# A change to a kernel

A Trainium2 kernel in raw Bass. Each change is traced through the code before it is run; then its result is given, and at the end why.

## The reference

~~~python
import numpy as np
import jax
import jax.numpy as jnp
def _softmax(x, axis=-1):
    return jax.nn.softmax(x, axis=axis)
def _gelu(x):
    return jax.nn.gelu(x, approximate=True)
def _silu(x):
    return jax.nn.silu(x)
def _sigmoid(x):
    return jax.nn.sigmoid(x)
def _layernorm(x, axis=-1, eps=1e-05):
    m = jnp.mean(x, axis=axis, keepdims=True)
    v = jnp.var(x, axis=axis, keepdims=True)
    return (x - m) / jnp.sqrt(v + eps)
def _scatter_add(tgt, idx, src, axis=0):
    return tgt.at[idx].add(src)
def _segment_sum(src, seg, n):
    return jax.ops.segment_sum(src, seg, n)
kernel_name = 'mk_gnn_preln_d1_gnn_r64_7d6331'
def setup_inputs(seed: int=0):
    np.random.seed(seed)
    _w = jnp.asarray
    def _rec_inputs():
        import jax
        import jax.numpy as jnp
        _gk = jax.random.key(seed)
        x = -0.000202 + 1 * jax.random.normal(jax.random.fold_in(_gk, 1), (100000, 128), jnp.float32)
        src = jax.random.randint(jax.random.fold_in(_gk, 2), (25000,), 0, 100000, jnp.int32)
        dst = jnp.minimum((100000 * jax.random.uniform(jax.random.fold_in(_gk, 3), (25000,)) ** 2.0).astype(jnp.int32), 99999)
        _o = jnp.argsort(dst, stable=True)
        src = src[_o]
        dst = dst[_o]
        edge_attr_20 = -8.62073e-06 + 0.999901 * jax.random.normal(jax.random.fold_in(_gk, 12), (25000, 20), jnp.float32)
        edge_weight = jax.random.uniform(jax.random.fold_in(_gk, 13), (25000,), jnp.float32, 0.0, 0.999999)
        return (x, src, dst, edge_attr_20, edge_weight)
    x, src, dst, edge_attr_20, edge_weight = _rec_inputs()
    def _L0_gnn_setup():
        import jax, jax.numpy as jnp
        import numpy as np
        N_ATOMS = 50000
        N_EDGES = 25000
        N_BASIS = 128
        N_RBF = 20
        N_FILT = 128
        LOG2 = float(np.log(2.0))
        def ssp(t):
            return jax.nn.softplus(t) - LOG2
        key = jax.random.key(seed)
        ks = jax.random.split(key, 12)
        s = lambda fan_in: 1.0 / np.sqrt(fan_in)
        return {'x': jax.random.normal(ks[0], (N_ATOMS, N_BASIS), dtype=jnp.float32), 'f_ij': jax.random.normal(ks[1], (N_EDGES, N_RBF), dtype=jnp.float32), 'rcut_ij': jax.random.uniform(ks[2], (N_EDGES,), dtype=jnp.float32), 'idx_i': jnp.sort(jax.random.randint(ks[3], (N_EDGES,), 0, N_ATOMS)), 'idx_j': jax.random.randint(ks[4], (N_EDGES,), 0, N_ATOMS), 'W_in2f': jax.random.normal(ks[5], (N_BASIS, N_FILT), dtype=jnp.float32) * s(N_BASIS), 'W_f1': jax.random.normal(ks[6], (N_RBF, N_FILT), dtype=jnp.float32) * s(N_RBF), 'b_f1': jnp.zeros((N_FILT,), dtype=jnp.float32), 'W_f2': jax.random.normal(ks[7], (N_FILT, N_FILT), dtype=jnp.float32) * s(N_FILT), 'b_f2': jnp.zeros((N_FILT,), dtype=jnp.float32), 'W_o1': jax.random.normal(ks[8], (N_FILT, N_BASIS), dtype=jnp.float32) * s(N_FILT), 'b_o1': jnp.zeros((N_BASIS,), dtype=jnp.float32), 'W_o2': jax.random.normal(ks[9], (N_BASIS, N_BASIS), dtype=jnp.float32) * s(N_BASIS), 'b_o2': jnp.zeros((N_BASIS,), dtype=jnp.float32)}
    _L0_gnn_all = _L0_gnn_setup()
    _L0_gnn_in = {k: v for k, v in _L0_gnn_all.items() if k in ('W_in2f', 'W_f1', 'b_f1', 'W_f2', 'b_f2', 'W_o1', 'b_o1', 'W_o2', 'b_o2')}
    del _L0_gnn_all
    return {'x': x, 'src': src, 'dst': dst, 'edge_attr_20': edge_attr_20, 'edge_weight': edge_weight, 'L0_gnn_W_in2f': _L0_gnn_in['W_in2f'], 'L0_gnn_W_f1': _L0_gnn_in['W_f1'], 'L0_gnn_b_f1': _L0_gnn_in['b_f1'], 'L0_gnn_W_f2': _L0_gnn_in['W_f2'], 'L0_gnn_b_f2': _L0_gnn_in['b_f2'], 'L0_gnn_W_o1': _L0_gnn_in['W_o1'], 'L0_gnn_b_o1': _L0_gnn_in['b_o1'], 'L0_gnn_W_o2': _L0_gnn_in['W_o2'], 'L0_gnn_b_o2': _L0_gnn_in['b_o2']}
def reference(x, src, dst, edge_attr_20, edge_weight, L0_gnn_W_in2f, L0_gnn_W_f1, L0_gnn_b_f1, L0_gnn_W_f2, L0_gnn_b_f2, L0_gnn_W_o1, L0_gnn_b_o1, L0_gnn_W_o2, L0_gnn_b_o2):
    import jax
    import jax.numpy as jnp
    def _L0_gnn_ref(x, f_ij, rcut_ij, idx_i, idx_j, W_in2f, W_f1, b_f1, W_f2, b_f2, W_o1, b_o1, W_o2, b_o2):
        import jax, jax.numpy as jnp
        import numpy as np
        N_ATOMS = 50000
        N_EDGES = 25000
        N_BASIS = 128
        N_RBF = 20
        N_FILT = 128
        LOG2 = float(np.log(2.0))
        def ssp(t):
            return jax.nn.softplus(t) - LOG2
        n_atoms = x.shape[0]
        h = x @ W_in2f
        Wij = ssp(f_ij @ W_f1 + b_f1) @ W_f2 + b_f2
        Wij = Wij * rcut_ij[:, None]
        x_ij = h[idx_j] * Wij
        agg = jax.ops.segment_sum(x_ij, idx_i, num_segments=n_atoms)
        out = ssp(agg @ W_o1 + b_o1) @ W_o2 + b_o2
        return out
    h = jnp.maximum(_layernorm(x, axis=-1), 0.0)
    x = x + _L0_gnn_ref(h, edge_attr_20, edge_weight, src, dst, L0_gnn_W_in2f, L0_gnn_W_f1, L0_gnn_b_f1, L0_gnn_W_f2, L0_gnn_b_f2, L0_gnn_W_o1, L0_gnn_b_o1, L0_gnn_W_o2, L0_gnn_b_o2)
    return x
_drawn_inputs = setup_inputs
def setup_inputs(seed=0):
    import zlib
    import numpy as np
    out = dict(_drawn_inputs(seed))
    spreads = {'L0_gnn_b_f1': (0.0, 0.8),
     'L0_gnn_b_f2': (0.0, 0.634),
     'L0_gnn_b_o1': (0.0, 0.1),
     'L0_gnn_b_o2': (0.0, 0.1)}
    factors = {}
    for name, (base, spread) in spreads.items():
        noise = np.random.default_rng([zlib.crc32(name.encode()), seed]).standard_normal(out[name].shape)
        drawn = base * np.exp(spread * noise) if base else spread * noise
        out[name] = jnp.asarray(drawn.astype(out[name].dtype))
    for name, factor in factors.items():
        out[name] = (out[name] * factor).astype(out[name].dtype)
    return out
~~~

## The kernel

This version passes the check below.

~~~python
import math
from contextlib import ExitStack
import concourse.bass as bass
from concourse import mybir
F32 = mybir.dt.float32
BF16 = mybir.dt.bfloat16
I32 = mybir.dt.int32
ALU = mybir.AluOpType
ACT = mybir.ActivationFunctionType
P = 128
NODES = 100000
EDGES = 25000
D = 128
RBF = 20
LN_EPS = 1e-5
LN2 = math.log(2.0)
EXP_CAP = 2.0**60
RSQRT_MAGIC = float(0x5F3759DF)
NEWTON = 3
TPC = 4
CHUNK = TPC * P
CHUNKS = -(-EDGES // CHUNK)
TILES = CHUNKS * TPC
GROUP = 7
GROUPS = CHUNKS // GROUP
GT = GROUP * TPC
TAIL = EDGES - (CHUNKS - 1) * CHUNK
ZROWS = 2048
ZBLOCKS = -(-NODES // ZROWS)
DUMP = ZBLOCKS * ZROWS
CLEAR_GROUPS = 1 + (ZBLOCKS - GROUP) // (2 * GROUP)
assert GROUP + 2 * GROUP * (CLEAR_GROUPS - 1) == ZBLOCKS
ROWS = 1024
RPP = ROWS // P
BLOCK = RPP * D
BLOCKS = -(-NODES // ROWS)
HALVES = 2 * BLOCKS
SLOTS = 7
LAG = 2
BGROUP = SLOTS
BGROUPS = BLOCKS // BGROUP
HGROUP = 2 * BGROUP
assert CHUNKS == GROUP * GROUPS and BLOCKS == BGROUP * BGROUPS and ROWS == 2 * TPC * P
def gnn_layer(nc, x, src, dst, edge_attr, edge_weight, w_in2f, w_f1, b_f1, w_f2, b_f2, w_o1, b_o1, w_o2, b_o2, out):
    agg = nc.dram_tensor("agg", (DUMP + CHUNK, D), F32, kind="Internal").ap()
    src_padded = nc.dram_tensor("src_padded", (CHUNKS, CHUNK), I32, kind="Internal").ap()
    with ExitStack() as ctx:
        def sb(name, shape, dt=F32):
            return ctx.enter_context(nc.sbuf_tensor(name, shape, dt))
        def ps(name):
            return ctx.enter_context(nc.psum_tensor(name, [P, CHUNK], F32))
        def sem(name):
            return ctx.enter_context(nc.semaphore(name))
        rows_io = sb("rows_io", [P, TILES * D])
        agg_in_sb = rows_io[:, 0 : SLOTS * BLOCK].rearrange("p (k f) -> p k f", k=SLOTS)
        x_sb = sb("x_sb", [P, SLOTS, BLOCK])
        feats = sb("feats", [P, CHUNKS, TPC * RBF])
        src_all = sb("src_all", [P, GROUP, CHUNK], I32)
        dst_idx = sb("dst_idx", [P, TILES], I32)
        agg_idx = sb("agg_idx", [P, TILES], I32)
        src_cols = sb("src_cols", [P, 2, TILES])
        weight = sb("weight", [P, TILES])
        dump_row = sb("dump_row", [P, TPC])
        dump_row_1 = sb("dump_row_1", [P, TPC])
        stats = sb("stats", [P, GT, 6])
        mean = sb("mean", [P, GT])
        per_edge = sb("per_edge", [P, 3, TPC + GT])
        src_now, src_less_dump, scale = (per_edge[:, i, :] for i in range(3))
        count = sb("count", [P, TPC])
        again = sb("again", [P, TPC])
        last = sb("last", [P, 2, TPC])
        last_before = sb("last_before", [P, 2, TPC])
        last_bf = sb("last_bf", [P, TPC], BF16)
        picked = sb("picked", [P, TPC])
        var = sb("var", [P, GT])
        ln_a = sb("ln_a", [P, GT])
        ln_b = sb("ln_b", [P, GT])
        rsq = sb("rsq", [P, GT])
        h = sb("h", [P, CHUNK])
        hT = sb("hT", [P, CHUNK])
        g = sb("g", [P, CHUNK])
        feat_in = sb("feat_in", [P, TPC * RBF])
        featT = sb("featT", [TPC * RBF, P])
        soft1 = sb("soft1", [P, CHUNK])
        act1 = sb("act1", [P, CHUNK])
        msg = sb("msg", [P, CHUNK])
        pairs = [sb(f"pairs{j}", [P, CHUNK - j * P]) for j in range(TPC)]
        aggT = [sb(f"aggT{k}", [P, CHUNK]) for k in range(2)]
        soft2 = [sb(f"soft2{k}", [P, CHUNK]) for k in range(2)]
        act2 = [sb(f"act2{k}", [P, CHUNK]) for k in range(2)]
        onward = [None, aggT[0][:, 0:P], aggT[0][:, P : 3 * P], aggT[1][:, 0 : 3 * P]]
        ident = sb("ident", [P, P])
        ident_bf = sb("ident_bf", [P, P], BF16)
        ones_bf = sb("ones_bf", [P, P], BF16)
        w_in = sb("w_in", [P, D])
        w1_at = sb("w1_at", [TPC * RBF, TPC, D])
        w2 = sb("w2", [P, D])
        wo1 = sb("wo1", [P, D])
        wo2 = sb("wo2", [P, D])
        half = sb("half", [P, 1])
        b1 = sb("b1", [P, 1])
        bo1 = sb("bo1", [P, 1])
        b1_ln2 = sb("b1_ln2", [P, 1])
        bo1_ln2 = sb("bo1_ln2", [P, 1])
        b2_rows = sb("b2_rows", [P, D])
        bo2_rows = sb("bo2_rows", [P, D])
        b2_bf = [sb(f"b2_bf{i}", [P, D], BF16) for i in range(3)]
        b2_parts = sb("b2_parts", [P, TPC, D], BF16)
        dst_rows = hT[:, :].bitcast(I32)
        dst_rows_f = g
        src_rows = act1[:, :].bitcast(I32)
        src_rows_f = soft1
        weight_rows = msg
        zeros = x_sb[:, 0:2, :]
        pair_mask = x_sb[:, 2, 0:CHUNK]
        dump_i = x_sb[:, 3, 0:TPC].bitcast(I32)
        bank = [ps(f"bank{k}") for k in range(6)]
        ps_mask = ps("ps_mask")
        ps_hT, ps_g, ps_a1, ps_w, ps_sum, ps_last = bank
        ps_fT = ps_hT[0 : TPC * RBF, 0:P]
        ps_aggT, ps_z2, ps_o = bank[0:2], bank[2:4], bank[4:6]
        seen = sem("seen")
        s_mine = sem("s_mine")
        s_init = sem("s_init")
        s_dst = sem("s_dst")
        s_src = sem("s_src")
        s_pad = sem("s_pad")
        s_wts = sem("s_wts")
        s_par = sem("s_par")
        s_bias = sem("s_bias")
        s_feat = sem("s_feat")
        s_zero = sem("s_zero")
        s_ident = sem("s_ident")
        s_iota = sem("s_iota")
        s_prep = sem("s_prep")
        s_pprep = sem("s_pprep")
        agg_done = sem("agg_done")
        gathered = [sem(f"gathered{c}") for c in range(GROUP)]
        scattered = [sem(f"scattered{j}") for j in range(TPC)]
        src_in = [sem(f"src_in{c}") for c in range(GROUP)]
        x_in = [sem(f"x_in{k}") for k in range(SLOTS)]
        agg_in = [sem(f"agg_in{k}") for k in range(SLOTS)]
        stored = [sem(f"stored{k}") for k in range(SLOTS)]
        bn_done = sem("bn_done")
        ln_step = sem("ln_step")
        h_done = sem("h_done")
        hT_ps = sem("hT_ps")
        hT_sb = sem("hT_sb")
        g_ps = sem("g_ps")
        g_sb = sem("g_sb")
        feat_sb = sem("feat_sb")
        fT_ps = sem("fT_ps")
        fT_sb = sem("fT_sb")
        a1_ps = sem("a1_ps")
        exp1 = sem("exp1")
        cap1 = sem("cap1")
        log1 = sem("log1")
        act1_sb = sem("act1_sb")
        w_ps = sem("w_ps")
        pairs_sb = sem("pairs_sb")
        last_sb = sem("last_sb")
        last_ps = sem("last_ps")
        onward_sb = sem("onward_sb")
        picked_sb = sem("picked_sb")
        chosen = sem("chosen")
        rows_set = sem("rows_set")
        msg_sb = sem("msg_sb")
        sum_ps = sem("sum_ps")
        msgs_ready = sem("msgs_ready")
        aggT_ps = sem("aggT_ps")
        aggT_sb = sem("aggT_sb")
        z2_ps = sem("z2_ps")
        exp2 = sem("exp2")
        cap2 = sem("cap2")
        log2 = sem("log2")
        act2_sb = sem("act2_sb")
        o_ps = sem("o_ps")
        added = sem("added")
        biased = sem("biased")
        block = ctx.enter_context(nc.Block())
        def tile_cols(t):
            return bass.ds(t * D, D)
        def block_rows(ap, m):
            at = min(m * ROWS, NODES - ROWS) if isinstance(m, int) else m * ROWS
            return ap[bass.ds(at, ROWS), :].rearrange("(p r) d -> p (r d)", p=P)
        full = CHUNKS - 1
        full_edges = full * CHUNK
        @block.sync
        def _(sp):
            def load_rows(tile, v, s):
                sp.dma_start(tile[0:full, :], v[0:full_edges].rearrange("(n i) -> n i", i=CHUNK)).then_inc(s, 16)
                sp.dma_start(tile[full:CHUNKS, 0:TAIL], v[full_edges:EDGES].rearrange("(n i) -> n i", n=1)).then_inc(s, 16)
            sp.wait_ge(s_init, 1)
            load_rows(dst_rows, dst, s_dst)
            sp.wait_ge(s_init, 2)
            load_rows(src_rows, src, s_src)
            sp.wait_ge(s_init, 3)
            load_rows(weight_rows, edge_weight, s_wts)
            for tile, v in ((b1, b_f1), (bo1, b_o1)):
                sp.dma_start(tile[:, :], v.rearrange("(p a) -> p a", a=1)).then_inc(s_bias, 16)
            for tile, v in ((b2_rows, b_f2), (bo2_rows, b_o2)):
                sp.dma_start(tile[:, :], v.rearrange("(a d) -> a d", a=1).to_broadcast([P, D])).then_inc(s_bias, 16)
            for tile, v in ((w_in, w_in2f), (w2, w_f2), (wo1, w_o1), (wo2, w_o2)):
                sp.dma_start(tile[:, :], v[:, :]).then_inc(s_par, 16)
            sp.wait_ge(s_init, 5)
            for i in range(TPC):
                sp.dma_start(w1_at[i * RBF : (i + 1) * RBF, i, :], w_f1[:, :]).then_inc(s_par, 16)
            by_quad = edge_attr[0:full_edges, :].rearrange("(n q i) k -> q n (i k)", q=P, i=TPC)
            sp.dma_start(feats[:, 0:full, :], by_quad).then_inc(s_feat, 16)
            sp.dma_start(feats[0 : TAIL // TPC, full, :], edge_attr[full_edges:EDGES, :].rearrange("(q i) k -> q (i k)", i=TPC)).then_inc(s_feat, 16)
            sp.wait_ge(s_prep, 4)
            sp.dma_start(src_padded[:, :], src_rows[0:CHUNKS, :]).then_inc(s_pad, 16)
            sp.wait_ge(s_pad, 16)
            def load_src(n, c):
                sp.dma_start(src_all[:, c, :], src_padded[bass.ds(n, 1), :].to_broadcast([P, CHUNK])).then_inc(src_in[c], 16)
            for c in range(GROUP):
                load_src(c, c)
            sp.wait_ge(s_init, 6)
            def clear(zb):
                sp.dma_start(agg[bass.ds(zb * ZROWS, ZROWS), :].rearrange("(p r) d -> p (r d)", p=P), zeros).then_inc(s_zero, 16)
            dump = agg[DUMP : DUMP + CHUNK, :].rearrange("(p r) d -> p (r d)", p=P)
            sp.dma_start(dump, x_sb[:, 0, 0:CHUNK]).then_inc(s_zero, 16)
            for zb in range(GROUP):
                clear(zb)
            def next_src(group, clears):
                for c in range(GROUP):
                    n = group * GROUP + c
                    sp.wait_ge(onward_sb, n - GROUP + 1)
                    load_src(n, c)
                    for i in range(clears):
                        clear(n * clears - GROUP * (clears - 1) + i)
            with sp.Fori(1, CLEAR_GROUPS) as group:
                next_src(group, 2)
            with sp.Fori(CLEAR_GROUPS, GROUPS) as group:
                next_src(group, 0)
            def load_x(m, k):
                sp.dma_start(x_sb[:, k, :], block_rows(x, m)).then_inc(x_in[k], 16)
            def load_agg(m, k):
                sp.dma_start(agg_in_sb[:, k, :], block_rows(agg, m)).then_inc(agg_in[k], 16)
            sp.wait_ge(s_zero, 16 * (ZBLOCKS + 1))
            sp.wait_ge(s_prep, 6)
            for m in range(SLOTS - LAG):
                load_x(m, m)
            sp.wait_ge(agg_done, 1)
            for m in range(SLOTS - LAG):
                load_agg(m, m)
            def turn(group, first=False, last=False):
                for k in range(BGROUP):
                    m = group * BGROUP + k
                    sp.wait_ge(added, 2 * m + 2)
                    if last and k == BGROUP - 1:
                        sp.wait_ge(stored[k - 1], 16 * BGROUPS)
                    sp.dma_start(block_rows(out, m), x_sb[:, k, :]).then_inc(stored[k], 16)
                    back = k - LAG
                    if back >= 0:
                        sp.wait_ge(stored[back], group * 16 + 16)
                    elif not first:
                        sp.wait_ge(stored[back % BGROUP], group * 16)
                    if not (last and back >= 0):
                        load_x(m + SLOTS - LAG, back % BGROUP)
                        load_agg(m + SLOTS - LAG, back % BGROUP)
            turn(0, first=True)
            with sp.Fori(1, BGROUPS - 1) as group:
                turn(group)
            turn(BGROUPS - 1, last=True)
            for k in range(BGROUP - LAG, BGROUP):
                sp.wait_ge(stored[k], 16 * BGROUPS)
        @block.gpsimd
        def _(gp):
            gp.memset(ident[:, :], 0.0).then_inc(s_ident, 1)
            gp.memset(pair_mask, 0.0).then_inc(s_ident, 1)
            gp.memset(ident_bf[:, :], 0.0).then_inc(s_ident, 1)
            gp.wait_ge(s_ident, 3)
            gp.affine_select(out=ident_bf[:, :], in_=ident_bf[:, :], compare_op=ALU.not_equal, fill=1.0, base=0, pattern=[[-1, P]], channel_multiplier=1).then_inc(s_ident, 1)
            gp.affine_select(out=ident[:, :], in_=ident[:, :], compare_op=ALU.not_equal, fill=1.0, base=0, pattern=[[-1, P]], channel_multiplier=1).then_inc(s_ident, 1)
            gp.affine_select(out=pair_mask, in_=pair_mask, compare_op=ALU.is_ge, fill=1.0, base=-1, pattern=[[-1, CHUNK]], channel_multiplier=1).then_inc(s_ident, 1)
            gp.iota(dump_i, pattern=[[P, TPC]], base=DUMP, channel_multiplier=1).then_inc(s_iota, 1)
            gp.memset(ones_bf[:, :], 1.0).then_inc(s_iota, 1)
            gp.wait_ge(s_prep, 2)
            for t in range(TILES):
                chunk = t // TPC
                c = chunk % GROUP
                if t % TPC == 0 and chunk >= GROUP:
                    gp.wait_ge(gathered[c], 16 * TPC * (chunk // GROUP))
                gp.indirect_dma_start(
                    rows_io[:, t * D : (t + 1) * D], None, x[:, :], bass.IndirectOffsetOnAxis(dst_idx[:, t : t + 1], 0)
                ).then_inc(gathered[c], 16)
            gp.wait_ge(s_zero, 16 * (ZBLOCKS + 1))
            for t in range(TILES):
                chunk, j = divmod(t, TPC)
                if j == 0:
                    gp.wait_ge(msgs_ready, chunk + 1)
                    gp.wait_ge(rows_set, chunk + 1)
                if chunk:
                    gp.wait_ge(scattered[j], 16 * chunk)
                gp.indirect_dma_start(
                    agg[:, :], bass.IndirectOffsetOnAxis(agg_idx[:, t : t + 1], 0), rows_io[:, t * D : (t + 1) * D], None, compute_op=ALU.add
                ).then_inc(scattered[j], 16)
            for j in range(TPC):
                gp.wait_ge(scattered[j], 16 * CHUNKS)
            gp.sem_inc(agg_done, 1)
            with gp.Fori(0, BGROUPS) as group:
                for k in range(BGROUP):
                    gp.wait_ge(x_in[k], group * 16 + 16)
                    rows = x_sb[:, k, :].rearrange("p (r d) -> p r d", d=D)
                    gp.tensor_tensor(rows, rows, bo2_rows[:, :].rearrange("p (a d) -> p a d", a=1).to_broadcast([P, RPP, D]), ALU.add).then_inc(biased, 1)
        @block.scalar
        def _(act):
            def copy_feats(n):
                act.activation(feat_in[:, :], feats[:, bass.ds(n, 1), :].rearrange("q n k -> q (n k)"), ACT.Copy).then_inc(feat_sb, 1)
            def evac_featT(n):
                act.wait_ge(fT_ps, n + 1)
                act.activation(featT[:, :], ps_fT, ACT.Copy).then_inc(fT_sb, 1)
            def exp_1(n):
                act.wait_ge(a1_ps, n + 1)
                act.activation(soft1[:, :], ps_a1[:, :], ACT.Exp, bias=b1[:, :]).then_inc(exp1, 1)
            def log_1(n):
                act.wait_ge(cap1, n + 1)
                act.activation(soft1[:, :], soft1[:, :], ACT.Ln, bias=half[:, :], scale=0.5).then_inc(log1, 1)
            def evac_hT(n):
                act.wait_ge(hT_ps, n + 1)
                act.activation(hT[:, :], ps_hT[:, :], ACT.Copy).then_inc(hT_sb, 1)
            def evac_g(n, first=False):
                if not first:
                    act.wait_ge(msg_sb, n)
                act.wait_ge(g_ps, n + 1)
                act.activation(g[:, :], ps_g[:, :], ACT.Copy).then_inc(g_sb, 1)
            def evac_sum(n):
                act.wait_ge(sum_ps, n + 1)
                act.sem_inc(seen, 1)
                act.activation(rows_io[:, bass.ds(n * CHUNK, CHUNK)], ps_sum[:, :], ACT.Copy).then_inc(msgs_ready, 1)
            def step(n, first=False, ahead=2):
                evac_hT(n)
                log_1(n)
                evac_g(n, first)
                if not first:
                    evac_sum(n - 1)
                if ahead >= 1:
                    evac_featT(n + 1)
                if ahead >= 2:
                    copy_feats(n + 2)
                if ahead >= 1:
                    exp_1(n + 1)
            act.preload_act_table_set("natural_log_exp_and_others")
            act.wait_ge(s_feat, 32)
            act.wait_ge(s_init, 7)
            act.wait_ge(s_bias, 64)
            copy_feats(0)
            evac_featT(0)
            copy_feats(1)
            exp_1(0)
            step(0, first=True)
            with act.Fori(1, CHUNKS - 2) as n:
                step(n)
            step(CHUNKS - 2, ahead=1)
            step(CHUNKS - 1, ahead=0)
            evac_sum(CHUNKS - 1)
            def half_block(b, u, out_of=3):
                if out_of & 4:
                    act.wait_ge(cap2, b - 1)
                    act.activation(soft2[u % 2][:, :], soft2[u % 2][:, :], ACT.Ln, bias=half[:, :], scale=0.5).then_inc(log2, 1)
                if out_of & 1:
                    act.wait_ge(aggT_ps, b + 1)
                    act.activation(aggT[u % 2][:, :], ps_aggT[u % 2][:, :], ACT.Copy).then_inc(aggT_sb, 1)
                if out_of & 2:
                    act.wait_ge(z2_ps, b)
                    k = (u - 1) % 2
                    act.activation(soft2[k][:, :], ps_z2[k][:, :], ACT.Exp, bias=bo1[:, :]).then_inc(exp2, 1)
            for u in range(HGROUP):
                half_block(u, u, (1, 3)[u] if u < 2 else 7)
            with act.Fori(1, BGROUPS) as group:
                for u in range(HGROUP):
                    half_block(group * HGROUP + u, u, 7)
            half_block(HALVES, 0, 6)
            half_block(HALVES + 1, 1, 4)
        @block.tensor
        def _(pe):
            def transpose_feats(n):
                pe.wait_ge(feat_sb, n + 1)
                pe.transpose(ps_fT, feat_in[:, :], ident[:, :]).then_inc(fT_ps, 1)
            def filter_1(n, first=False):
                if not first:
                    pe.wait_ge(act1_sb, n)
                pe.wait_ge(fT_sb, n + 1)
                for i in range(TPC):
                    mm = pe.matmul(ps_a1[:, i::TPC], w1_at[:, i, :], featT[:, :], start=True, stop=True)
                mm.then_inc(a1_ps, 1)
            def rows_product(bank, lhs, w, parts=None):
                if parts is not None:
                    pe.matmul(bank[:, :], ones_bf[:, :], parts, start=True, stop=True)
                for j in range(TPC):
                    tile = bank[:, j * D : (j + 1) * D]
                    mm = pe.matmul(tile, lhs[:, j * P : (j + 1) * P], w[:, :], start=parts is None, stop=True, skip_group_check=parts is not None)
                return mm
            def filter_2(n, first=False):
                if not first:
                    pe.wait_ge(msg_sb, n)
                pe.wait_ge(act1_sb, n + 1)
                rows_product(ps_w, act1, w2, b2_parts[:, :, :].rearrange("p j d -> p (j d)")).then_inc(w_ps, 1)
            def transpose_h(n):
                pe.wait_ge(h_done, n + 1)
                for j in range(TPC):
                    tr = pe.transpose(ps_hT[:, j * P : (j + 1) * P], h[:, j * P : (j + 1) * P], ident[:, :])
                tr.then_inc(hT_ps, 1)
            def in2f(n, first=False):
                if not first:
                    pe.wait_ge(g_sb, n)
                pe.wait_ge(hT_sb, n + 1)
                rows_product(ps_g, hT, w_in).then_inc(g_ps, 1)
            def sum_pairs(n, first=False):
                if not first:
                    pe.wait_ge(msgs_ready, n)
                    pe.wait_ge(onward_sb, n)
                pe.wait_ge(pairs_sb, n + 1)
                pe.wait_ge(msg_sb, n + 1)
                for to in range(TPC):
                    terms = [(pairs[j][:, (to - j) * P : (to - j + 1) * P], msg[:, j * D : (j + 1) * D]) for j in range(to + 1)]
                    if not first:
                        terms += [(onward[i][:, to * P : (to + 1) * P], rows_io[:, bass.ds((n - 1) * CHUNK + i * D, D)]) for i in range(to + 1, TPC)]
                    for q, (lhs, rhs) in enumerate(terms):
                        mm = pe.matmul(ps_sum[:, to * D : (to + 1) * D], lhs, rhs, start=q == 0, stop=q == len(terms) - 1)
                mm.then_inc(sum_ps, 1)
            def spread_last(n):
                pe.wait_ge(last_sb, n + 1)
                for j in range(TPC - 1):
                    mm = pe.matmul(ps_last[:, j * P : (j + 1) * P], last_bf[:, j : j + 1].to_broadcast([P, P]), ident_bf[:, :], start=True, stop=True)
                mm.then_inc(last_ps, 1)
            def step(n, first=False, second=False, ahead=True):
                if not first:
                    sum_pairs(n - 1, first=second)
                transpose_h(n)
                in2f(n, first)
                if ahead:
                    transpose_feats(n + 1)
                filter_2(n, first)
                if not first:
                    spread_last(n)
                if ahead:
                    filter_1(n + 1)
            pe.wait_ge(s_ident, 6)
            for k, rows in enumerate((dst_rows_f, src_rows_f, weight_rows)):
                if k < 2:
                    pe.wait_ge(s_prep, (1, 3)[k])
                else:
                    pe.wait_ge(s_wts, 32)
                for j in range(TPC):
                    tr = pe.transpose(bank[k][:, j * CHUNKS : (j + 1) * CHUNKS], rows[0:CHUNKS, j * P : (j + 1) * P], ident[0:CHUNKS, 0:CHUNKS])
                tr.then_inc(s_pprep, 1)
            pe.wait_ge(s_par, 16 * 8)
            pe.wait_ge(s_prep, 6)
            pe.wait_ge(s_iota, 2)
            transpose_feats(0)
            filter_1(0, first=True)
            step(0, first=True)
            step(1, second=True)
            with pe.Fori(2, CHUNKS - 1) as n:
                step(n)
            step(CHUNKS - 1, ahead=False)
            sum_pairs(CHUNKS - 1)
            def half_block(b, u, group, parts=7, early=False):
                if parts & 1:
                    k = u // 2
                    if u % 2 == 0:
                        pe.wait_ge(agg_in[k], group * 16 + 16)
                    for j in range(TPC):
                        at = (u % 2 * TPC + j) * D
                        tr = pe.transpose(ps_aggT[u % 2][:, j * P : (j + 1) * P], agg_in_sb[:, k, at : at + D], ident[:, :])
                    tr.then_inc(aggT_ps, 1)
                if parts & 4:
                    k = (u - 3) % 2
                    if not early:
                        pe.wait_ge(added, b - 4)
                    pe.wait_ge(act2_sb, b - 2)
                    rows_product(ps_o[k], act2[k], wo2).then_inc(o_ps, 1)
                if parts & 2:
                    k = (u - 1) % 2
                    pe.wait_ge(aggT_sb, b)
                    pe.matmul(ps_z2[k][:, :], wo1[:, :], aggT[k][:, :], start=True, stop=True).then_inc(z2_ps, 1)
            pe.wait_ge(msgs_ready, CHUNKS)
            for u in range(HGROUP):
                half_block(u, u, 0, 1 if u < 1 else 3 if u < 3 else 7, early=u < 5)
            with pe.Fori(1, BGROUPS) as group:
                for u in range(HGROUP):
                    half_block(group * HGROUP + u, u, group)
            half_block(HALVES, 0, None, 6)
            half_block(HALVES + 1, 1, None, 4)
            half_block(HALVES + 2, 2, None, 4)
        @block.vector
        def _(dve):
            dve.memset(dst_rows, 0).then_inc(s_init, 1)
            dve.memset(src_rows, DUMP + CHUNK - 1).then_inc(s_init, 1)
            dve.memset(weight_rows[:, :], 0.0).then_inc(s_init, 1)
            dve.memset(w1_at[:, :, :], 0.0).then_inc(s_init, 1)
            dve.memset(feats[:, full, :], 0.0).then_inc(s_init, 1)
            dve.memset(zeros, 0.0).then_inc(s_init, 1)
            dve.memset(half[:, :], 0.5).then_inc(s_init, 1)
            mine = 0
            def own(instruction):
                nonlocal mine
                mine += 1
                instruction.then_inc(s_mine, 1)
                dve.wait_ge(s_mine, mine)
            def columns(table, bank):
                return dve.tensor_copy(table.rearrange("p (n j) -> p n j", j=TPC), bank[:, 0:TILES].rearrange("p (j n) -> p n j", j=TPC))
            dve.wait_ge(s_dst, 32)
            dve.tensor_copy(dst_rows_f[0:CHUNKS, :], dst_rows[0:CHUNKS, :]).then_inc(s_prep, 1)
            dve.wait_ge(s_pprep, 1)
            columns(dst_idx[:, :], bank[0]).then_inc(s_prep, 1)
            dve.wait_ge(s_src, 32)
            dve.tensor_scalar(src_rows_f[0:CHUNKS, :], src_rows[0:CHUNKS, :], 1.0, None, ALU.add).then_inc(s_prep, 1)
            dve.wait_ge(s_prep, 3)
            dve.tensor_copy(src_rows[0:CHUNKS, :], src_rows_f[0:CHUNKS, :]).then_inc(s_prep, 1)
            dve.wait_ge(s_ident, 6)
            own(dve.tensor_copy(ps_mask[:, :], pair_mask))
            dve.wait_ge(s_iota, 1)
            own(dve.tensor_copy(dump_row[:, :], dump_i))
            own(dve.tensor_scalar(dump_row_1[:, :], dump_row[:, :], 1.0, None, ALU.add))
            dve.wait_ge(s_pprep, 3)
            own(columns(src_cols[:, 0, :], bank[1]))
            tiles = "p (n j) -> p n j"
            own(dve.tensor_tensor(
                src_cols[:, 1, :].rearrange(tiles, j=TPC), src_cols[:, 0, :].rearrange(tiles, j=TPC),
                dump_row_1[:, :].rearrange("p (a j) -> p a j", a=1).to_broadcast([P, CHUNKS, TPC]), ALU.subtract,
            ))
            own(dve.memset(per_edge[:, :, :], 0.0))
            columns(weight[:, :], bank[2]).then_inc(s_prep, 1)
            dve.wait_ge(s_bias, 64)
            own(dve.tensor_scalar(b1_ln2[:, :], b1[:, :], -LN2, None, ALU.add))
            own(dve.tensor_scalar(bo1_ln2[:, :], bo1[:, :], -LN2, None, ALU.add))
            own(dve.memset(b2_parts[:, :, :], 0.0))
            for i in range(3):
                own(dve.tensor_copy(b2_bf[i][:, :], b2_rows[:, :]))
                if i < 2:
                    own(dve.tensor_tensor(b2_rows[:, :], b2_rows[:, :], b2_bf[i][:, :], ALU.subtract))
                one = slice(32 * i, 32 * i + 1)
                own(dve.tensor_copy(b2_parts[one, :, :], b2_bf[i][one, :].rearrange("p (a d) -> p a d", a=1).to_broadcast([1, TPC, D])))
            own(dve.memset(again[:, :], 0.0))
            dve.wait_ge(s_pad, 16)
            dve.wait_ge(s_prep, 5)
            dve.nop().then_inc(s_prep, 1)
            def stats_of(n, c, group):
                dve.wait_ge(gathered[c], 16 * TPC * (group + 1))
                for j in range(TPC):
                    bn = dve.bn_stats(stats[:, c * TPC + j, :], rows_io[:, tile_cols(n * TPC + j)])
                bn.then_inc(bn_done, 1)
            LN_STEPS = 12 + 3 * NEWTON
            def finish_stats(group):
                k = 0
                def then(instruction):
                    nonlocal k
                    k += 1
                    instruction.then_inc(ln_step, 1)
                    dve.wait_ge(ln_step, group * LN_STEPS + k)
                mean0, mean1, m20, m21 = (stats[:, :, i] for i in (1, 4, 2, 5))
                dve.wait_ge(bn_done, (group + 1) * GROUP)
                then(dve.tensor_tensor(mean[:, :], mean0, mean1, ALU.add))
                then(dve.tensor_tensor(ln_a[:, :], mean0, mean1, ALU.subtract))
                then(dve.tensor_tensor(var[:, :], m20, m21, ALU.add))
                then(dve.tensor_scalar(mean[:, :], mean[:, :], 0.5, None, ALU.mult))
                then(dve.scalar_tensor_tensor(ln_a[:, :], ln_a[:, :], 0.25, ln_a[:, :], ALU.mult, ALU.mult))
                then(dve.tensor_scalar(var[:, :], var[:, :], 1.0 / D, LN_EPS, ALU.mult, ALU.add))
                then(dve.tensor_tensor(var[:, :], var[:, :], ln_a[:, :], ALU.add))
                then(dve.tensor_single_scalar(ln_b[:, :].bitcast(I32), var[:, :].bitcast(I32), 1, ALU.logical_shift_right))
                then(dve.tensor_scalar(rsq[:, :].bitcast(I32), ln_b[:, :].bitcast(I32), -1.0, RSQRT_MAGIC, ALU.mult, ALU.add))
                for _ in range(NEWTON):
                    then(dve.tensor_tensor(ln_a[:, :], rsq[:, :], rsq[:, :], ALU.mult))
                    then(dve.scalar_tensor_tensor(ln_a[:, :], ln_a[:, :], -0.5, var[:, :], ALU.mult, ALU.mult))
                    then(dve.scalar_tensor_tensor(rsq[:, :], ln_a[:, :], 1.5, rsq[:, :], ALU.add, ALU.mult))
                then(dve.tensor_copy(per_edge[:, :, 0:TPC], per_edge[:, :, GT:]))
                then(dve.tensor_copy(per_edge[:, 0:2, TPC:], src_cols[:, :, bass.ds(group * GT, GT)]))
                then(dve.tensor_tensor(scale[:, TPC:], rsq[:, :], weight[:, bass.ds(group * GT, GT)], ALU.mult))
                assert k == LN_STEPS
            def find_pairs(n, c, group, first=False):
                dve.wait_ge(src_in[c], group * 16 + 16)
                if not first:
                    dve.tensor_copy(last_before[:, :, :], last[:, :, :])
                    dve.wait_ge(sum_ps, n)
                for j in range(TPC):
                    k = (c + 1) * TPC + j
                    op = dve.scalar_tensor_tensor(
                        pairs[j][:, :], src_all[:, c, j * P :], src_now[:, k : k + 1], ps_mask[:, 0 : CHUNK - j * P],
                        ALU.is_equal, ALU.mult, accum_out=count[:, j : j + 1],
                    )
                op.then_inc(pairs_sb, 1)
                dve.wait_ge(pairs_sb, n + 1)
                now = slice((c + 1) * TPC, (c + 2) * TPC)
                twice = count[:, :].rearrange("p (a j) -> p a j", a=1).to_broadcast([P, 2, TPC])
                dve.tensor_scalar(last_bf[:, :], count[:, :], 1.0, None, ALU.is_equal).then_inc(last_sb, 1)
                dve.scalar_tensor_tensor(last[:, :, :], twice, 1.0, per_edge[:, 0:2, now], ALU.is_equal, ALU.mult).then_inc(picked_sb, 1)
            def find_onward(n, c):
                dve.wait_ge(last_ps, n + 1)
                dve.wait_ge(picked_sb, n + 2)
                for i in range(1, TPC):
                    op = dve.scalar_tensor_tensor(
                        onward[i], src_all[:, c, 0 : i * P], last_before[:, 0, i : i + 1], ps_last[:, 0 : i * P],
                        ALU.is_equal, ALU.mult, accum_out=again[:, i : i + 1],
                    )
                op.then_inc(onward_sb, 1)
                dve.wait_ge(onward_sb, n + 1)
                set_rows(n, last_before[:, 1, :])
            def set_rows(n, of_last):
                dve.scalar_tensor_tensor(picked[:, :], again[:, :], 0.0, of_last, ALU.is_equal, ALU.mult).then_inc(chosen, 1)
                dve.wait_ge(chosen, n + 1)
                dve.tensor_tensor(agg_idx[:, bass.ds(n * TPC, TPC)], picked[:, :], dump_row[:, :], ALU.add).then_inc(rows_set, 1)
            def messages(n, c):
                dve.wait_ge(w_ps, n + 1)
                dve.wait_ge(g_sb, n + 1)
                for j in range(TPC):
                    k, cols = c * TPC + j, slice(j * D, (j + 1) * D)
                    op = dve.scalar_tensor_tensor(msg[:, cols], ps_w[:, cols], scale[:, k : k + 1], g[:, cols], ALU.mult, ALU.mult)
                op.then_inc(msg_sb, 1)
            def centre(n, c):
                for j in range(TPC):
                    k = c * TPC + j
                    op = dve.tensor_scalar(h[:, j * P : (j + 1) * P], rows_io[:, tile_cols(n * TPC + j)], mean[:, k : k + 1], 0.0, ALU.subtract, ALU.max)
                op.then_inc(h_done, 1)
            def step(n, c, group, first=False, lead=True):
                if not first:
                    messages(n - 1, c)
                    dve.wait_ge(hT_ps, n)
                centre(n, c)
                dve.wait_ge(exp1, n + 1)
                dve.tensor_scalar(soft1[:, :], soft1[:, :], EXP_CAP, None, ALU.min).then_inc(cap1, 1)
                if lead:
                    stats_of(n + GROUP, c, group + 1)
                dve.wait_ge(log1, n + 1)
                dve.scalar_tensor_tensor(act1[:, :], ps_a1[:, :], b1_ln2[:, :], soft1[:, :], ALU.add, ALU.max).then_inc(act1_sb, 1)
                find_pairs(n, c, group, first)
                if not first:
                    find_onward(n - 1, c)
            for c in range(GROUP):
                stats_of(c, c, 0)
            finish_stats(0)
            for c in range(GROUP):
                step(c, c, 0, first=c == 0)
            finish_stats(1)
            with dve.Fori(1, GROUPS - 1) as group:
                for c in range(GROUP):
                    step(group * GROUP + c, c, group)
                finish_stats(group + 1)
            for c in range(GROUP):
                step((GROUPS - 1) * GROUP + c, c, GROUPS - 1, lead=False)
            messages(CHUNKS - 1, GROUP)
            dve.memset(again[:, :], 0.0).then_inc(onward_sb, 1)
            dve.wait_ge(onward_sb, CHUNKS)
            dve.wait_ge(picked_sb, CHUNKS)
            set_rows(CHUNKS - 1, last[:, 1, :])
            def half_block(b, u, group, parts=7, early=False):
                if parts & 1:
                    if not early:
                        dve.wait_ge(o_ps, b - 3)
                    dve.wait_ge(log2, b - 1)
                    k = u % 2
                    dve.scalar_tensor_tensor(act2[k][:, :], ps_z2[k][:, :], bo1_ln2[:, :], soft2[k][:, :], ALU.add, ALU.max).then_inc(act2_sb, 1)
                if parts & 2:
                    dve.wait_ge(exp2, b)
                    k = (u - 1) % 2
                    dve.tensor_scalar(soft2[k][:, :], soft2[k][:, :], EXP_CAP, None, ALU.min).then_inc(cap2, 1)
                if parts & 4:
                    v = (u - 3) % HGROUP
                    if v % 2 == 0:
                        dve.wait_ge(biased, (group if u >= 3 else group - 1) * BGROUP + v // 2 + 1)
                    dve.wait_ge(o_ps, b - 2)
                    rows = x_sb[:, v // 2, (v % 2) * CHUNK : (v % 2 + 1) * CHUNK]
                    dve.tensor_tensor(rows, ps_o[v % 2][:, :], rows, ALU.add).then_inc(added, 1)
            for u in range(1, HGROUP):
                half_block(u, u, 0, 2 if u < 2 else 3 if u < 3 else 7, early=u < 4)
            with dve.Fori(1, BGROUPS) as group:
                for u in range(HGROUP):
                    half_block(group * HGROUP + u, u, group)
            half_block(HALVES, 0, BGROUPS)
            half_block(HALVES + 1, 1, BGROUPS, 5)
            half_block(HALVES + 2, 2, BGROUPS, 4)
_INS = [
    "x", "src", "dst", "edge_attr_20", "edge_weight", "L0_gnn_W_in2f", "L0_gnn_W_f1", "L0_gnn_b_f1",
    "L0_gnn_W_f2", "L0_gnn_b_f2", "L0_gnn_W_o1", "L0_gnn_b_o1", "L0_gnn_W_o2", "L0_gnn_b_o2",
]
def kernel(**inputs):
    import numpy as _np
    import concourse.bacc as _bacc
    from concourse import mybir as _mybir
    from concourse.bass_utils import run_bass_kernel_spmd as _run
    nc = _bacc.Bacc("TRN2", target_bir_lowering=False, num_devices=1)
    arrays, args = {}, []
    for name in _INS:
        a = _np.ascontiguousarray(inputs[name])
        arrays[f"in_{name}_dram"] = a
        args.append(nc.dram_tensor(f"in_{name}_dram", a.shape, _mybir.dt.from_np(a.dtype), kind="ExternalInput").ap())
    args.append(nc.dram_tensor("out_0_dram", (NODES, D), F32, kind="ExternalOutput").ap())
    gnn_layer(nc, *args)
    r = _run(nc, [arrays], core_ids=[0])
    return r.results[0]["out_0_dram"]
~~~

## The check

Each version is built for the chip and then run in the instruction-level simulator with its race detector on. The run must end, and the outputs must be finite and agree with the reference within bounds. A version can fail by a data race, a semaphore race, a deadlock, NaN or inf, wrong values, a read of memory that it has not written, or a refusal by the build. The simulator fills memory that was never written with NaN and refuses most reads of bytes that still belong to an earlier tile.

## Change 1, to the kernel above

~~~diff
--- before.py
+++ after.py
@@ -114,10 +114,10 @@
         zeros = x_sb[:, 0:2, :]
         pair_mask = x_sb[:, 2, 0:CHUNK]
         dump_i = x_sb[:, 3, 0:TPC].bitcast(I32)
-        bank = [ps(f"bank{k}") for k in range(6)]
+        bank = [ps(f"bank{k}") for k in range(7)]
         ps_mask = ps("ps_mask")
-        ps_hT, ps_g, ps_a1, ps_w, ps_sum, ps_last = bank
-        ps_fT = ps_hT[0 : TPC * RBF, 0:P]
+        ps_hT, ps_g, ps_a1, ps_w, ps_sum, ps_last = bank[0:6]
+        ps_fT = bank[6][0 : TPC * RBF, 0:P]
         ps_aggT, ps_z2, ps_o = bank[0:2], bank[2:4], bank[4:6]
         seen = sem("seen")
         s_mine = sem("s_mine")
@@ -165,6 +165,7 @@
         chosen = sem("chosen")
         rows_set = sem("rows_set")
         msg_sb = sem("msg_sb")
+        paired = sem("paired")
         sum_ps = sem("sum_ps")
         msgs_ready = sem("msgs_ready")
         aggT_ps = sem("aggT_ps")
@@ -330,15 +331,15 @@
                 act.sem_inc(seen, 1)
                 act.activation(rows_io[:, bass.ds(n * CHUNK, CHUNK)], ps_sum[:, :], ACT.Copy).then_inc(msgs_ready, 1)
             def step(n, first=False, ahead=2):
+                log_1(n)
                 evac_hT(n)
-                log_1(n)
-                evac_g(n, first)
-                if not first:
-                    evac_sum(n - 1)
                 if ahead >= 1:
                     evac_featT(n + 1)
                 if ahead >= 2:
                     copy_feats(n + 2)
+                if not first:
+                    evac_sum(n - 1)
+                evac_g(n, first)
                 if ahead >= 1:
                     exp_1(n + 1)
             act.preload_act_table_set("natural_log_exp_and_others")
@@ -410,15 +411,21 @@
             def sum_pairs(n, first=False):
                 if not first:
                     pe.wait_ge(msgs_ready, n)
-                    pe.wait_ge(onward_sb, n)
                 pe.wait_ge(pairs_sb, n + 1)
                 pe.wait_ge(msg_sb, n + 1)
                 for to in range(TPC):
-                    terms = [(pairs[j][:, (to - j) * P : (to - j + 1) * P], msg[:, j * D : (j + 1) * D]) for j in range(to + 1)]
-                    if not first:
-                        terms += [(onward[i][:, to * P : (to + 1) * P], rows_io[:, bass.ds((n - 1) * CHUNK + i * D, D)]) for i in range(to + 1, TPC)]
-                    for q, (lhs, rhs) in enumerate(terms):
-                        mm = pe.matmul(ps_sum[:, to * D : (to + 1) * D], lhs, rhs, start=q == 0, stop=q == len(terms) - 1)
+                    for j in range(to + 1):
+                        at = (to - j) * P
+                        mm = pe.matmul(ps_sum[:, to * D : (to + 1) * D], pairs[j][:, at : at + P], msg[:, j * D : (j + 1) * D], start=j == 0, stop=j == to)
+                mm.then_inc(paired, 1)
+                if first:
+                    pe.nop().then_inc(sum_ps, 1)
+            def sum_onward(n):
+                pe.wait_ge(onward_sb, n)
+                for to in range(TPC - 1):
+                    for i in range(to + 1, TPC):
+                        sent = rows_io[:, bass.ds((n - 1) * CHUNK + i * D, D)]
+                        mm = pe.matmul(ps_sum[:, to * D : (to + 1) * D], onward[i][:, to * P : (to + 1) * P], sent, start=False, stop=True, skip_group_check=True)
                 mm.then_inc(sum_ps, 1)
             def spread_last(n):
                 pe.wait_ge(last_sb, n + 1)
@@ -429,9 +436,11 @@
                 if not first:
                     sum_pairs(n - 1, first=second)
                 transpose_h(n)
-                in2f(n, first)
                 if ahead:
                     transpose_feats(n + 1)
+                if not first and not second:
+                    sum_onward(n - 1)
+                in2f(n, first)
                 filter_2(n, first)
                 if not first:
                     spread_last(n)
@@ -457,6 +466,7 @@
                 step(n)
             step(CHUNKS - 1, ahead=False)
             sum_pairs(CHUNKS - 1)
+            sum_onward(CHUNKS - 1)
             def half_block(b, u, group, parts=7, early=False):
                 if parts & 1:
                     k = u // 2
@@ -574,7 +584,7 @@
                 dve.wait_ge(src_in[c], group * 16 + 16)
                 if not first:
                     dve.tensor_copy(last_before[:, :, :], last[:, :, :])
-                    dve.wait_ge(sum_ps, n)
+                    dve.wait_ge(paired, n)
                 for j in range(TPC):
                     k = (c + 1) * TPC + j
                     op = dve.scalar_tensor_tensor(
@@ -590,6 +600,7 @@
             def find_onward(n, c):
                 dve.wait_ge(last_ps, n + 1)
                 dve.wait_ge(picked_sb, n + 2)
+                dve.wait_ge(sum_ps, n + 1)
                 for i in range(1, TPC):
                     op = dve.scalar_tensor_tensor(
                         onward[i], src_all[:, c, 0 : i * P], last_before[:, 0, i : i + 1], ps_last[:, 0 : i * P],
@@ -606,7 +617,7 @@
                 dve.wait_ge(w_ps, n + 1)
                 dve.wait_ge(g_sb, n + 1)
                 for j in range(TPC):
-                    k, cols = c * TPC + j, slice(j * D, (j + 1) * D)
+                    k, cols = (c + 1) * TPC + j, slice(j * D, (j + 1) * D)
                     op = dve.scalar_tensor_tensor(msg[:, cols], ps_w[:, cols], scale[:, k : k + 1], g[:, cols], ALU.mult, ALU.mult)
                 op.then_inc(msg_sb, 1)
             def centre(n, c):
@@ -616,7 +627,6 @@
                 op.then_inc(h_done, 1)
             def step(n, c, group, first=False, lead=True):
                 if not first:
-                    messages(n - 1, c)
                     dve.wait_ge(hT_ps, n)
                 centre(n, c)
                 dve.wait_ge(exp1, n + 1)
@@ -626,6 +636,7 @@
                 dve.wait_ge(log1, n + 1)
                 dve.scalar_tensor_tensor(act1[:, :], ps_a1[:, :], b1_ln2[:, :], soft1[:, :], ALU.add, ALU.max).then_inc(act1_sb, 1)
                 find_pairs(n, c, group, first)
+                messages(n, c)
                 if not first:
                     find_onward(n - 1, c)
             for c in range(GROUP):
@@ -640,7 +651,6 @@
                 finish_stats(group + 1)
             for c in range(GROUP):
                 step((GROUPS - 1) * GROUP + c, c, GROUPS - 1, lead=False)
-            messages(CHUNKS - 1, GROUP)
             dve.memset(again[:, :], 0.0).then_inc(onward_sb, 1)
             dve.wait_ge(onward_sb, CHUNKS)
             dve.wait_ge(picked_sb, CHUNKS)
~~~

### Trace

1. The hunks in order.
 - PSUM: `bank` grows from 6 to 7 tiles, and `ps_fT` moves from `ps_hT` to `bank[6]`.
 - A semaphore `paired` is added.
 - ACT `step` is now `log_1`, `evac_hT`, `evac_featT(n+1)`, `copy_feats(n+2)`, `evac_sum(n-1)`, `evac_g(n)`, `exp_1(n+1)`.
 - PE `sum_pairs` keeps only the in-chunk terms and increments `paired`. For the first chunk a `nop` increments `sum_ps`. The new `sum_onward` adds the carry terms with `start=False` and increments `sum_ps`.
 - PE `step` places `transpose_feats` and `sum_onward(n-1)` before `in2f`. The tail gains `sum_onward(CHUNKS - 1)`.
 - DVE: `find_pairs` waits on `paired`, and `find_onward` gains a wait on `sum_ps`. `messages` indexes `(c + 1) * TPC + j` and moves after `find_pairs(n)`. The last `messages` call is removed.

2. PSUM space: 7 banks plus `ps_mask` is 8 tiles of 512 fp32, 2 KiB each, so 16 KiB per partition. That is exactly the 8 banks there are. It fits.

3. Is `ps_fT` safe in its own bank? `transpose_feats(n+1)` waits for `feat_sb` n+2. That comes from `copy_feats(n+1)`, which ACT issues after `evac_featT(n)`, and ACT is a strict FIFO. The old read is done before the new write. For feat_in, `copy_feats(n+2)` follows the `fT_ps` wait for n+2. For featT, `evac_featT(n+1)` follows `exp_1(n)`, which waited for `a1_ps` n+1.

4. ACT order, middle trip n=10.
 - `log_1` needs `cap1` 11. DVE gives it after `exp1` 11, which comes from the end of ACT trip 9.
 - `evac_hT` needs `hT_ps` 11. PE first runs `sum_pairs(9)`, needing `msgs_ready` 9, `pairs_sb` 10 and `msg_sb` 10, all from trips 9.
 - `evac_sum(9)` needs `sum_ps` 10 from `sum_onward(9)`, which needs `onward_sb` 9, incremented by `find_onward(8)` at the end of DVE trip 9.
 - `evac_g(10)` needs `msg_sb` 10 and `g_ps` 11; `in2f(10)` needs `g_sb` 10 and `hT_sb` 11.
 - DVE `messages(10)` needs `w_ps` 11 and `g_sb` 11. Both sit downstream only of `act1_sb` 11, already issued by DVE.
 - `find_onward(9)` needs `last_ps` 10 from `spread_last(10)` and `sum_ps` 10. Neither depends on it.
 No cycle.

5. First trips. At n=0, `messages(0)` waits for `w_ps` 1 and `g_sb` 1, and PE and ACT step 0 supply both. At n=1, `sum_pairs(0, first=True)` adds 1 to `paired` and the nop adds 1 to `sum_ps`. `find_pairs(1)` waits for `paired` 1. At n=2, `sum_onward(1)` waits for `onward_sb` 1 from `find_onward(0)`. At the end, `sum_onward(48)` waits for 48, given by `find_onward(47)` in DVE trip 48. The counts agree.

6. Does the nop release a read too soon? The Trainium skill's PSUM page says an increment on a trailing nop is not a completion signal for an engine instruction, so `sum_ps` 1 alone does not cover the matmuls of chunk 0. However, ACT reaches `evac_sum(0)` only after `evac_hT(1)` waited for `hT_ps` 2, set by `transpose_h(1)`, issued on PE after `sum_pairs(0)`. Matmuls complete in program order, so that wait covers them. DVE's `find_onward(0)` writes `onward`, which no matmul has yet read. The `msg` and `pairs` reuse is guarded by `paired`, which sits on a real matmul. The nop is harmless here.

7. Other reuse.
 - `msg`: `messages(n)` follows `find_pairs(n)`, whose `paired` n covers `sum_pairs(n-1)`.
 - `act1(n)` overwrites what `filter_2(n-1)` read; DVE waited for `w_ps` n in the previous `messages`.
 - `g`: `evac_g(n)` waits for `msg_sb` n.
 - `onward`: `find_onward(n-1)` waits for `sum_ps` n.
 - `ps_last`: `spread_last(n)` follows `sum_onward(n-1)`, which waited for `onward_sb` n-1, so the DVE read is done.
 - `ps_hT`: `transpose_h(n)` comes after PE's own `hT_sb` n wait in `in2f(n-1)`.
 - `ps_sum`: `sum_pairs(n-1)` waits for `msgs_ready` n-1, which also covers the `rows_io` rows that `sum_onward(n-1)` reads.

8. The scale index. `per_edge` holds TPC carried columns, then GT of the group. Chunk n at slot c lies at (c+1)*4+j. The old call gave chunk n-1 with `c * TPC`, the same columns. For n=7, c=0, group 1, `finish_stats(1)` has filled columns 4 to 31, so `messages(7, 0)` reads columns 4 to 7. Correct.

9. Do the accumulations in `ps_sum` survive until `sum_onward`? Each `to` issues its j=0 matmul with `start=j == 0`, over columns 128·to to 128·to+127 of one 2 KiB bank and all 128 partitions. The PSUM page says a first-flag matmul clears the written bits of the whole bank in the quadrants it writes, leaving the data. Bits by hand:
 - to=0: start, bits set on block 0.
 - to=1: start clears block 0's bits, then sets block 1's.
 - to=2: start clears block 1's, then sets block 2's.
 - to=3: start clears block 2's, then sets block 3's; j=1..3 accumulate there.
 At `paired`, only block 3 has bits set. Blocks 0, 1 and 2 hold correct data with clear bits.

10. `sum_onward` then issues, for to=0, i=1 with `start=False`. Block 0's bits are clear, so the product overwrites the in-chunk sum and sets the bits; i=2 and i=3 add to the carry only. For to=1, i=2 overwrites block 1; for to=2, i=3 overwrites block 2. Nothing else issued between sets those bits: `transpose_h` and `transpose_feats` write other banks. `skip_group_check=True` removes the group check's objection.

11. Contrast: `rows_product` with `parts` uses a single start over the full 512 columns, leaving every bit set, and later matmuls with start off add. `sum_pairs` has no such whole-bank start.

12. Effect: from chunk 1 on, `evac_sum` copies for tiles 0 to 2 only the carry from the previous chunk's later tiles. For a source absent there the carry is zero. About three quarters of the edges lose their own message sum, and the scatter adds near-zero rows. Values stay finite, since all operands are written and finite. With 25000 edges the affected `agg` rows, and so the output rows, differ plainly.

13. Weighing: no deadlock, no unguarded reuse, and the bank total fits exactly. The nop increment is the only questionable signal, and `hT_ps` covers it. The lost partial sums in blocks 0 to 2 of `ps_sum` occur on every schedule. The forecast is finite wrong values.

Verdict before the run: it gives wrong values (chance of passing: 4 in 100).

### Result

The version gave wrong values.

~~~text
output 0 (100000, 128): relative error 1.018e-01 (under 2e-2 is asked for); farthest at (56354, 4): 0.9268242716789246 for 3.6010494232177734
~~~

## Trying a fix

Steps 9 and 10 found it: `start=j == 0` in `sum_pairs` clears the bank's bits four times. The relative error 1.018e-01, and 0.9268 for 3.6010 at (56354, 4), fit the sums then overwritten. Only the first matmul into `ps_sum` may start.

~~~diff
--- before.py
+++ after.py
@@ -417,5 +417,5 @@
                     for j in range(to + 1):
                         at = (to - j) * P
-                        mm = pe.matmul(ps_sum[:, to * D : (to + 1) * D], pairs[j][:, at : at + P], msg[:, j * D : (j + 1) * D], start=j == 0, stop=j == to)
+                        mm = pe.matmul(ps_sum[:, to * D : (to + 1) * D], pairs[j][:, at : at + P], msg[:, j * D : (j + 1) * D], start=to == 0, stop=True, skip_group_check=to > 0)
                 mm.then_inc(paired, 1)
                 if first:
~~~

For `to` 0 there is one matmul, so one start clears the bank's bits per chunk. Each later block's first product finds clear bits and overwrites; the rest add, and `sum_onward` then finds every bit set. The old data was evacuated under the `msgs_ready` wait. `skip_group_check` has the same use in `rows_product`. No count or space changes; the remaining risk is a fault hidden behind the wrong values. Chance of passing: 90 in 100.

The patched version passed the check.

The pass confirms the cause: with one start per chunk, `sum_onward` adds to all of blocks 0 to 2. The patch cures the fault, adds no wait and keeps the split; it gives up the group check on blocks 1 to 3. The code shows no other place with this slip. The pass does not prove the other hunks singly, and the patched version was not run on a chip.

## Why change 1 failed

The deciding rule is the Trainium skill's PSUM rule: a start clears the written bits of the whole bank in the quadrants it writes, and a matmul without start overwrites where the bit is clear. In the original kernel each `to` finished its pair and onward terms before the next start, so the clearing did no damage. A chip would be harmed too: the skill page measured this loss on trn2, with no error raised.

The trace in hindsight. The forecast of finite wrong values was right. Steps 9 and 10 decided it, following the written bits block by block.

Step 4 is false in "Both sit downstream only of `act1_sb` 11": `g_sb` 11 comes from `evac_g(10)`, which needs `msg_sb` 10 and `g_ps` 11 and follows `evac_sum(9)`, hence `sum_ps` 10 and `onward_sb` 9. `w_ps` 11 comes from `filter_2(10)`, which PE issues after `sum_onward(9)`. All of these rest on work that DVE issued earlier, so there is still no cycle.

Step 8 is false in "the same columns" for the last chunk of every group but the final one: the old `messages(6, 0)` read the carried columns 0 to 3, the new `messages(6, 6)` reads 28 to 31. The values are equal.

The patched version passed, which settles the doubts on order, the `nop` and the scale index for the simulator only.

To carry over. When one PSUM accumulation is split so that later matmuls with `start=False` resume a column block of a bank, list which blocks have their written bits set when the first of those later matmuls is issued. Every start there clears the bits of the other blocks in the quadrants it writes.
